# Graph attention, linear-attention mixing and a weighted feed-forward block with token ranking

A Trainium2 kernel in raw Bass, and a series of changes to it. Each change is traced through the code, then its result is given.

The kernel projects node tokens into a gather table, then walks over `NG` groups of 512 edges; GpSimd gathers source rows into the four-slot ring `G`, DVE forms logits, messages and one-hot matrices, PE sums messages per destination block in PSUM, and ACT takes the exponentials and the rescale factors. A running maximum is turned by PE, taken by DVE and spread back by PE through bank 5. Before the group loop, PE, ACT and DVE compute a context product and add the mixed tokens into `x`; after it, a feed-forward stage and a token ranking finish the layer. Each engine runs its own program, ordered by named semaphores, some of them seeded by `gp.sem_inc`, and by registers such as `n`, which on PE, ACT and DVE advances once per group.

## The inputs

The reference program's inputs, by name, type and shape:

~~~text
x: float32 [3125, 256]
src: int32 [50000]
dst: int32 [50000]
edge_weight: float32 [50000]
L0_gnn_W: float32 [4, 256, 64]
L0_gnn_a_src: float32 [4, 64, 1]
L0_gnn_a_dst: float32 [4, 64, 1]
L0_mix_W_qkv: float32 [256, 384]
L0_mix_W_out: float32 [128, 256]
L0_mix_b_out: float32 [256]
L0_ffn_attention_mask: float32 [8, 1, 1, 128]
L0_ffn_wr: float32 [256, 1]
L0_ffn_br: float32 [1]
L0_ffn_w1: float32 [256, 1024]
L0_ffn_b1: float32 [1024]
L0_ffn_w2: float32 [1024, 256]
L0_ffn_b2: float32 [256]
~~~

## The kernel

This version passes the check below. Parts that the changes do not touch are left out, as marked.

~~~python
from contextlib import ExitStack
import numpy as np
import concourse.bass as bass
from concourse import mybir
P = 128
F32 = mybir.dt.float32
BF16 = mybir.dt.bfloat16
I32 = mybir.dt.int32
U16 = mybir.dt.uint16
ALU = mybir.AluOpType
ACT = mybir.ActivationFunctionType
AX = mybir.AxisListType
HEADS, OUT_F = 4, 64
MIX_HEADS, DIM_HEAD = 4, 32
NEG_SLOPE, LN_EPS, DEN_EPS = 0.2, 1e-5, 1e-10
LOWEST = -3.0e38
TILES = 4
RING = 4
LISTS = 8
BODY = 5
def gps_layer(nc, x_in, src_in, dst_in, ew_in, gw_in, gas_in, gad_in, wqkv_in, wout_in, bout_in,
              wr_in, br_in, w1_in, b1_in, w2_in, b2_in, out):
    N, D = x_in.shape
    E = src_in.shape[0]
    NB = -(-N // P)
    REST = N - (NB - 1) * P
    HF = HEADS * OUT_F
    ROW = HF + HEADS
    QK = MIX_HEADS * DIM_HEAD
    ADV = HEADS + QK
    HW = ROW + ADV
    FF = w1_in.shape[1]
    FC = FF // P
    KC = D // P
    GE = TILES * P
    NG = -(-E // GE)
    EREST = E - (NG - 1) * GE
    PAD = GE - EREST
    PREST = EREST // TILES
    LOOPS = NG // LISTS
    KSEL = max(1, int(0.5 * N))
    KK = KSEL - 1 if KSEL > 1 else 1
    assert EREST % TILES == 0 and D == HF == 256 and NB % BODY == 0 and QK == P
    htab = nc.dram_tensor("htab", (NB * P, ROW), F32, kind="Internal").ap()
    dstu_d = nc.dram_tensor("dstu_d", (NG, GE), U16, kind="Internal").ap()
    dstm_d = nc.dram_tensor("dstm_d", (NG * GE,), I32, kind="Internal").ap()
    meta_d = nc.dram_tensor("meta_d", (NG, 3), I32, kind="Internal").ap()
    low_d = nc.dram_tensor("low_d", (NG, 1), I32, kind="Internal").ap()
    w_d = nc.dram_tensor("w_d", (NB, P), F32, kind="Internal").ap()
    with ExitStack() as ctx:
        def sb(name, shape, dt=F32):
            return ctx.enter_context(nc.sbuf_tensor(name, shape, dt))
        def sem(name):
            return ctx.enter_context(nc.semaphore(name))
        ps = ctx.enter_context(nc.psum_tensor("ps", [P, 8, 512], F32))
# ... lines 56 to 103 left out
        G = sb("G", [P, RING, TILES, ROW])
# ... lines 105 to 142 left out
        S = {}
        for name in ("constants_ready y_weighted gelu_table masks_ready k_padding_zero wqkv_loaded "
# ... lines 145 to 148 left out
                     "last_dst_loaded padding_loaded attn_dst_split kmax_steps k_exp ksum_steps ek_turned "
                     "ek_taken context_summed context_taken c2_multiplied c2_taken mix_multiplied mix_added "
                     "edge_max logit_sum logit_leaky logit_weighted max_turned running_max max_spread "
                     "max_copied exp_ready messages_ready columns_last columns_block attn_dst_last "
                     "attn_dst_block onehot_last onehot_block summed_last summed_block added_last added_block "
                     "added_first sums_split factor_last factor_block factor_first max_kept_first "
                     "max_kept_last max_kept_block final_factors denominator_steps x1_steps weight_ready "
                     "weights_turned weights_taken weights_stored weights_spread counted rank_steps xn2_added "
                     "xn2_ready xn2_turned xn2T_ready hidden_ready gelu_ready y_ready y_taken out_staged "
                     "split_steps acc_zeroed").split():
            S[name] = sem("s_" + name)
        s_x = [sem(f"ld_x{i}") for i in range(NB // BODY)]
        s_tab = [sem(f"s_tab{i}") for i in range(BODY)]
        s_list = [sem(f"s_list{i}") for i in range(LISTS)]
        s_g = [sem(f"gathered{i}") for i in range(RING)]
        s_out = [sem(f"s_out{i}") for i in range(4)]
        FIRST_BATCHES = ((0, 1), (1, BODY - 1))
        TURN_BANKS, MIX_BANKS = (3, 4, 6), (3, 4, 6, 7)
        WT_AT = 6
        DLP = 12
        block = ctx.enter_context(nc.Block())
        def groups(step, peeled=True):
            def run(eng):
                for q in range(LISTS if peeled else 0):
                    step(q, q)
                with eng.Fori(1, LOOPS - 1):
                    for q in range(LISTS):
                        step(None, q)
                for g in range((LOOPS - 1) * LISTS, NG):
                    step(g, g % LISTS)
            return run
        numbers = iter(range(1000))
        def registers(eng, *values):
            made = []
            for v in values:
                made.append(eng.alloc_register(name=f"r{next(numbers)}"))
                eng.reg_mov(made[-1], v)
            return made
        def load_ranges(eng, regs, cursor, slot):
            eng.load([r for k in range(2) for r in regs[slot + k]], meta[0:1, bass.ds(eng.snap(cursor, min_val=0, max_val=NG // 2 - 1) * 6, 6)])
            eng.reg_add(cursor, cursor, 1)
        def blocks_of(eng, regs, slot):
            return tuple(eng.snap(r, min_val=0, max_val=NB - 1) for r in regs[slot])
        @block.sync
        def _(sp):
            with nc.allow_non_contiguous_dma(reason="weights, edge columns"):
                full = (NG - 1) * GE
                def load_tokens(i):
                    lo = i * BODY
                    if i < NB // BODY - 1:
                        sp.dma_start(x[:, lo:lo + BODY, :], x_in[lo * P:(lo + BODY) * P, :].rearrange("(b p) c -> p b c", p=P)).then_inc(s_x[i], 16)
                    else:
                        sp.dma_start(x[:, lo:NB - 1, :], x_in[lo * P:(NB - 1) * P, :].rearrange("(b p) c -> p b c", p=P)).then_inc(s_x[i], 16)
                        sp.wait_ge(S["constants_ready"], 1)
                        sp.dma_start(x[0:REST, NB - 1, :], x_in[(NB - 1) * P:N, :]).then_inc(s_x[i], 16)
# ... lines 204 to 207 left out
                for which, array in enumerate((gas_in, gad_in)):
                    sp.dma_start(avec[:, which, :], array.rearrange("(a h) o b -> a (h o b)", a=1).to_broadcast([P, HF])).then_inc(S["a_loaded"], 16)
                for kc in range(KC):
                    sp.dma_start(wbig[:, kc, HW - QK:HW], wqkv_in[kc * P:(kc + 1) * P, 2 * QK:3 * QK]).then_inc(S["wqkv_loaded"], 16)
                    sp.dma_start(wqk[:, kc, :], wqkv_in[kc * P:(kc + 1) * P, 0:2 * QK]).then_inc(S["wqkv_loaded"], 16)
                load_tokens(1)
                sp.dma_start(boutb[:, :], bout_in.rearrange("(a d) -> a d", a=1).to_broadcast([P, D])).then_inc(S["b_out_loaded"], 16)
                sp.dma_start(dl[0:NG - 1, :], dst_in[0:full].rearrange("(g j) -> g j", j=GE)).then_inc(S["dst_loaded"], 16)
                sp.dma_start(dl[NG - 1:NG, 0:EREST], dst_in[full:E].rearrange("(g j) -> g j", g=1)).then_inc(S["dst_loaded"], 16)
# ... lines 217 to 231 left out
                def store_rows(t):
                    sp.wait_ge(S["rows_staged"], t + 1)
                    sp.dma_start(htab[t * P:(t + 1) * P, :], hst[:, t % BODY, :]).then_inc(s_tab[t % BODY], 16)
                m, row = registers(sp, 4, 0)
                def step(g, q):
                    if g is None or g >= LISTS:
                        sp.wait_ge(S["onehot_last"], m)
                        sp.sem_inc(S["sp_go"], 1)
                        sp.reg_add(m, m, 1)
                    r = sp.snap(row, min_val=0, max_val=NG - 2) if g is None else g
                    last = g == NG - 1
                    sp.dma_start(dstb[:, q, :], dstu_d[bass.ds(r, 1), :].to_broadcast([P, GE])).then_inc(s_list[q], 16)
                    sp.dma_start(dmr[:, q, :], dstm_d[bass.ds(r * GE, GE)].rearrange("(p k) -> p k", k=TILES)).then_inc(s_list[q], 16)
                    for tile, array in ((srcr, src_in), (wtr, ew_in), (dcr, dst_in)):
                        if last:
                            sp.dma_start(tile[0:PREST, q, :], array[full:E].rearrange("(p k) -> p k", k=TILES)).then_inc(s_list[q], 16)
                            sp.dma_start(tile[PREST:P, q, :], array[E - PAD:E].rearrange("(p k) -> p k", k=TILES)).then_inc(S["padding_loaded"], 16)
                        else:
                            sp.dma_start(tile[:, q, :], array[bass.ds(r * GE, GE)].rearrange("(p k) -> p k", k=TILES)).then_inc(s_list[q], 16)
                    sp.reg_add(row, row, 1)
# ... lines 252 to 267 left out
                sp.wait_ge(S["weights_stored"], 16)
                sp.dma_start(wrow, w_d.rearrange("(a b) p -> a (b p)", a=1).to_broadcast([P, NB * P])).then_inc(S["weights_spread"], 16)
                for t in range(NB):
                    rows = P if t < NB - 1 else REST
# ... lines 272 to 276 left out
        def _(gp):
            gp.memset(x[:, NB - 1, :], 0.0).then_inc(S["constants_ready"], 1)
            gp.memset(dlast[:, :], -1).then_inc(S["constants_ready"], 1)
            gp.memset(neg1[:, :], -1).then_inc(S["constants_ready"], 1)
            gp.iota(iota[:, :], [[1, P]], base=0, channel_multiplier=0, allow_small_or_imprecise_dtypes=True).then_inc(S["constants_ready"], 1)
            gp.iota(part[:, :], [[0, 1]], base=0, channel_multiplier=1, allow_small_or_imprecise_dtypes=True).then_inc(S["constants_ready"], 1)
            gp.iota(nodeid[:, :], [[P, NB]], base=0, channel_multiplier=1, allow_small_or_imprecise_dtypes=True).then_inc(S["constants_ready"], 1)
            gp.iota(blkbase[:, :], [[P, NB]], base=0, channel_multiplier=0, allow_small_or_imprecise_dtypes=True).then_inc(S["constants_ready"], 1)
            gp.memset(eps[:, :], LN_EPS).then_inc(S["constants_ready"], 1)
            gp.memset(ones[:, :], 1.0).then_inc(S["constants_ready"], 1)
            gp.memset(zrow[:, :], 0.0).then_inc(S["constants_ready"], 1)
            gp.memset(et[:, :, :], LOWEST).then_inc(S["constants_ready"], 1)
            gp.memset(Rlast[:, :], LOWEST).then_inc(S["constants_ready"], 1)
            gp.memset(fsc[:, :], 0.0).then_inc(S["constants_ready"], 1)
            gp.memset(ctxT[:, :], 0.0).then_inc(S["constants_ready"], 1)
            gp.memset(acc[:, :, :], 0.0).then_inc(S["acc_zeroed"], 1)
            for name, c in dict(attn_dst_last=1, logit_sum=1, logit_leaky=1, logit_weighted=1, edge_max=1, max_turned=2, running_max=2,
                                exp_ready=3, max_spread=3, max_copied=3, messages_ready=3, onehot_last=3, summed_last=4, factor_last=4,
                                max_kept_last=4, added_last=5, columns_block=1, attn_dst_block=1, onehot_block=1, summed_block=1,
                                added_block=1, factor_block=1, max_kept_block=1, added_first=1, factor_first=1, max_kept_first=1,
                                sums_split=2).items():
                gp.sem_inc(S[name], c)
            gp.wait_ge(S["b_out_loaded"], 16)
            for t in range(NB):
                if t == NB - BODY:
                    gp.wait_ge(S["tables_stored"], 80)
                    gp.tensor_tensor(iotab, iota[:, :].unsqueeze(1).to_broadcast([P, NB, P]), blkbase[:, :].unsqueeze(2).to_broadcast([P, NB, P]), ALU.add).then_inc(S["block_iota_ready"], 1)
                gp.wait_ge(S["xn_ready"], t + 1)
                gp.tensor_tensor(x[:, t, :], x[:, t, :], boutb[:, :], ALU.add).then_inc(S["b_out_added"], 1)
            for j in range(BODY):
                gp.wait_ge(s_tab[j], 16 * (NB // BODY))
            n, lists = registers(gp, 4, 0)
            def step(g, q):
                if q == 0:
                    gp.reg_add(lists, lists, 16 * 5)
                if g == NG - 1:
                    gp.wait_ge(S["padding_loaded"], 48)
                gp.wait_ge(s_list[q], lists)
                gp.sem_inc(S["gp_go"], 1)
                if g is None or g >= RING:
                    gp.wait_ge(S["messages_ready"], n)
                    gp.sem_inc(S["gp_go"], 1)
                    gp.reg_add(n, n, 1)
                for k in range(TILES):
                    gp.indirect_dma_start(G[:, q % RING, k, :], None, htab, bass.IndirectOffsetOnAxis(ap=srcr[:, q, k:k + 1], axis=0)).then_inc(s_g[q % RING], 16)
            groups(step)(gp)
            for t in range(NB):
                gp.wait_ge(S["xn2_ready"], t + 1)
                gp.tensor_tensor(x[:, t, :], x[:, t, :], acc[:, t, 0:D], ALU.add).then_inc(S["xn2_added"], 1)
            for t in range(NB):
                gp.wait_ge(S["y_taken"], t + 1)
# ... lines 328 to 332 left out
                gp.wait_ge(S["y_weighted"], t + 1)
                gp.tensor_tensor(ob[:, t % 4, :], ob[:, t % 4, :], x[:, t, :], ALU.add).then_inc(S["out_staged"], 1)
        @block.tensor
        def _(pe):
# ... lines 337 to 373 left out
            def add_dst(p, b, columns):
                for k in range(TILES):
                    for j in range(3):
                        m = pe.matmul(ps[:, p, 4 * k:4 * k + 4], ohT[:, columns, k:GE:TILES], ad3[:, bass.ds(b, 1), j, :].rearrange("p a h -> p (a h)"),
                                      start=False, stop=False, skip_group_check=True)
                return m
            def expand(q, ready):
                first, _, last = blocks_of(pe, regs, q)
                p = q % 2
                pe.matmul(ps[:, p, 0:16], zrow[:, 0:P], zrow[:, 0:16], start=True, stop=False, skip_group_check=True)
                with pe.If(first < last):
                    with pe.Fori(first, last) as b:
                        pe.reg_add(expanded, expanded, 1)
                        pe.wait_ge(S["columns_block"], expanded)
                        add_dst(p, b, 1).then_inc(S["attn_dst_block"], 1)
                pe.wait_ge(S["columns_last"], ready)
                add_dst(p, last, 0).then_inc(S["attn_dst_last"], 1)
            def turn(q, ready):
                pe.wait_ge(S["edge_max"], ready)
                pe.transpose(ps[0:1, 2, 0:P], rm[:, q % 2:q % 2 + 1], ident[:, :]).then_inc(S["max_turned"], 1)
            def spread(q, ready):
                pe.wait_ge(S["running_max"], ready)
                if ready is n:
                    pe.wait_ge(S["exp_ready"], n)
                pe.matmul(ps[:, 5, 0:1], ones[:, :], rg[:, q % 2:q % 2 + 1], start=True, stop=True).then_inc(S["max_spread"], 1)
            def add_messages(p, tiles=range(TILES)):
                for k in tiles:
                    m = pe.matmul(ps[:, 3 + p, 0:ROW], oh[:, p, k, :], msg[:, p, k, :], start=(k == 0), stop=(k == TILES - 1))
                return m
            def sums(q, between):
                _, start, last = blocks_of(pe, regs, q)
                p = q % 2
                pe.wait_ge(S["messages_ready"], n)
                pe.wait_ge(S["added_last"], n)
                with pe.If(start < last):
                    with pe.Fori(start, last) as b:
                        pe.wait_ge(S["added_block"], visited)
                        pe.reg_add(visited, visited, 1)
                        pe.wait_ge(S["onehot_block"], visited)
                        add_messages(p).then_inc(S["summed_block"], 1)
                pe.wait_ge(S["added_block"], visited)
                pe.wait_ge(S["onehot_last"], n)
                add_messages(p, [0])
                between()
                add_messages(p, range(1, TILES)).then_inc(S["summed_last"], 1)
            load_ranges(pe, regs, cursor, 0)
            load_ranges(pe, regs, cursor, 2)
            expand(0, 1)
            for t in range(NB + 2):
# ... lines 423 to 426 left out
                if t < NB:
# ... lines 428 to 430 left out
                    if t >= 3:
                        pe.wait_ge(S["ek_taken"], t - 2)
                    pe.transpose(ps[:, TURN_BANKS[t % 3], 0:P], kq[:, 0, t * P:(t + 1) * P], ident[:, :]).then_inc(S["ek_turned"], 1)
                if t >= 2:
                    u = t - 2
                    pe.wait_ge(S["ek_taken"], u + 1)
                    pe.matmul(ps[:, 7, 0:P], adv[:, u, HEADS:ADV], ekt[:, u % BODY, :], start=(u == 0), stop=(u == NB - 1)).then_inc(S["context_summed"], 1)
            spread(0, 3)
            turn(1, 3)
            expand(2, 3)
            pe.wait_ge(S["context_taken"], MIX_HEADS)
            pe.wait_ge(S["late_weights_loaded"], 16 * 9)
            pe.matmul(ps[:, 6, 0:D], ctxT[:, :], wout[:, :], start=True, stop=True).then_inc(S["c2_multiplied"], 1)
            pe.wait_ge(S["c2_taken"], 1)
            for t in range(NB):
                if t >= 4:
                    pe.wait_ge(S["mix_added"], t - 3)
                pe.matmul(ps[:, MIX_BANKS[t % 4], 0:D], kq[:, 1, t * P:(t + 1) * P], C2[:, :], start=True, stop=True).then_inc(S["mix_multiplied"], 1)
            pe.wait_ge(S["mix_added"], NB)
            def step(g, q):
                sums(q, lambda: spread(q + 1, n) if g is None or g + 1 < NG else None)
                if q % 2 == 1 and (g is None or g + 3 < NG):
                    load_ranges(pe, regs, cursor, (q + 3) % LISTS)
                if g is None or g + 2 < NG:
                    turn(q + 2, n)
                if g is None or g + 3 < NG:
                    expand((q + 3) % LISTS, n)
                pe.reg_add(n, n, 1)
            groups(step)(pe)
            def turn_tokens(t):
                pe.wait_ge(S["xn2_ready"], t + 1)
                if t >= 2:
                    pe.wait_ge(S["xn2T_ready"], t - 1)
                for kc in range(KC):
                    m = pe.transpose(ps[:, t % 2, kc * P:(kc + 1) * P], acc[:, t, kc * P:(kc + 1) * P], ident[:, :])
                m.then_inc(S["xn2_turned"], 1)
            def up(t):
                pe.wait_ge(S["xn2T_ready"], t + 1)
                for half in range(2):
                    if t >= 1:
                        pe.wait_ge(S["gelu_ready"], 2 * t - 1 + half)
                    for c in range(half * FC // 2, (half + 1) * FC // 2):
                        for kc in range(KC):
                            m = pe.matmul(ps[:, 2 + half, (c % 4) * P:(c % 4 + 1) * P], w1[:, kc, c * P:(c + 1) * P], xnT[:, t % BODY, kc, :],
                                          start=(kc == 0), stop=(kc == KC - 1))
                    m.then_inc(S["hidden_ready"], 1)
            def down(t):
                pe.wait_ge(S["gelu_ready"], 2 * t + 1)
                if t == 2:
                    pe.wait_ge(S["c2_taken"], 2)
                if t >= 3:
                    pe.wait_ge(S["y_taken"], t - 2)
                for c in range(FC):
                    if c == FC // 2:
                        pe.wait_ge(S["gelu_ready"], 2 * t + 2)
                    m = pe.matmul(ps[:, 4 + t % 3, 0:D], hT[:, t % 2, c, :], w2[:, c, :], start=(c == 0), stop=(c == FC - 1))
                m.then_inc(S["y_ready"], 1)
# ... lines 488 to 500 left out
        def _(act):
            act.wait_ge(S["constants_ready"], 15)
            def deviation(base, n, mvs):
                act.wait_ge(S["mean_var_ready"], mvs)
                act.activation(sd[:, base:base + n], mv[:, base:base + n, 1:2].rearrange("p a b -> p (a b)"), ACT.Sqrt, bias=eps[:, 0:1]).then_inc(S["deviation_ready"], 1)
            def evacuate_kq(t):
                act.wait_ge(S["kq_projected"], t + 1)
                act.activation(kq[:, :, t * P:(t + 1) * P], ps[:, 4 + t % 2, 0:2 * P].rearrange("p (c n) -> p c n", c=2), ACT.Copy).then_inc(S["kq_taken"], 1)
            deviation(0, BODY, BODY)
            for t in range(NB):
# ... lines 511 to 521 left out
            def exponentiate(i):
                lo, hi = i * BODY * P, min((i + 1) * BODY * P, N)
                act.activation(kq[:, 0, lo:hi], kq[:, 0, lo:hi], ACT.Exp, bias=kmax[:, 1:2], accum_out=ksums[:, i:i + 1]).then_inc(S["k_exp"], 1)
            act.wait_ge(S["kmax_steps"], 2)
            exponentiate(0)
            exponentiate(1)
            for t in range(NB):
# ... lines 529 to 531 left out
                if t >= BODY:
                    act.wait_ge(S["context_summed"], t - BODY + 1)
                act.activation(ekt[:, t % BODY, :], ps[:, TURN_BANKS[t % 3], 0:P], ACT.Copy).then_inc(S["ek_taken"], 1)
            act.wait_ge(S["ranges_loaded"], 32)
            n, n3, n5, copies, cursor, blocks, joined = registers(act, 4, 3, 5, 5, 0, 1, 1)
            regs = [registers(act, 0, 0, 0) for _ in range(LISTS)]
            def rescale(f, p, b, done, count, fdone):
                act.sem_inc(S["act_go"], 1)
                act.activation(f[:, p:p + 1], Rlast[:, bass.ds(b, 1)], ACT.Exp, bias=negR[:, p:p + 1]).then_inc(S[done], 1)
                act.wait_ge(S[done], count)
                act.sem_inc(S["act_go"], 1)
                act.activation(Rlast[:, bass.ds(b, 1)], Rsb[:, p:p + 1], ACT.Copy).then_inc(S[fdone], 1)
            def split_sums(q):
                first, start, _ = blocks_of(act, regs, q)
                with act.If(first < start):
                    act.wait_ge(S["summed_last"], n)
                    act.sem_inc(S["act_go"], 1)
                    before = act.snap(n, min_val=5, max_val=NG + 4) - 5
                    for half in range(2):
                        act.activation(parts[:, half, :], ps[:, 3 + q % 2, 0:ROW], ACT.Copy, scale=mask[:, half, bass.ds(before, 1)]).then_inc(S["sums_split"], 1)
            def step(g, q):
                p = q % 2
                if q % 2 == 0:
                    load_ranges(act, regs, cursor, q)
                first, start, last = blocks_of(act, regs, q)
                act.wait_ge(S["max_spread"], n)
                act.activation(negR[:, p:p + 1], ps[:, 5, 0:1], ACT.Copy, scale=-1.0).then_inc(S["max_copied"], 1)
                act.activation(Rsb[:, p:p + 1], ps[:, 5, 0:1], ACT.Copy).then_inc(S["max_copied"], 1)
                act.wait_ge(S["summed_last"], n3)
                act.wait_ge(S["max_copied"], copies)
                act.activation(msg[:, p, :, HF:ROW], et[:, p, 0:16].rearrange("p (k h) -> p k h", k=TILES), ACT.Exp, bias=negR[:, p:p + 1]).then_inc(S["exp_ready"], 1)
                act.wait_ge(S["added_last"], n)
                act.wait_ge(S["max_kept_last"], n)
                act.wait_ge(S["max_kept_first"], joined)
                act.sem_inc(S["act_go"], 1)
                if g != 0:
                    split_sums((q - 1) % LISTS)
                with act.If(start < last):
                    with act.Fori(start, last) as b:
                        act.wait_ge(S["added_block"], blocks)
                        act.wait_ge(S["max_kept_block"], blocks)
                        act.reg_add(blocks, blocks, 1)
                        rescale(fsc, p, b, "factor_block", blocks, "max_kept_block")
                with act.If(first < start):
                    act.reg_add(joined, joined, 1)
                    rescale(fscM, p, first, "factor_first", joined, "max_kept_first")
                act.wait_ge(S["added_block"], blocks)
                act.wait_ge(S["max_kept_block"], blocks)
                act.wait_ge(S["max_kept_first"], joined)
                rescale(fsc, p, last, "factor_last", n5, "max_kept_last")
                for r, by in ((n, 1), (n3, 1), (n5, 1), (copies, 2)):
                    act.reg_add(r, r, by)
            act.wait_ge(S["masks_ready"], 2)
            groups(step)(act)
            act.wait_ge(S["added_last"], n)
            split_sums((NG - 1) % LISTS)
            act.wait_ge(S["max_kept_last"], n)
            act.wait_ge(S["max_kept_block"], blocks)
            act.wait_ge(S["max_kept_first"], joined)
            act.activation(Fin[:, :], Rlast[:, :], ACT.Exp, bias=negR[:, (NG - 1) % 2:(NG - 1) % 2 + 1]).then_inc(S["final_factors"], 1)
            act.wait_ge(S["c2_multiplied"], 2)
            act.activation(b1[:, :], ps[:, 6, 0:FC], ACT.Copy).then_inc(S["c2_taken"], 1)
            def take_tokens(t):
                act.wait_ge(S["xn2_turned"], t + 1)
                if t >= BODY:
                    act.wait_ge(S["hidden_ready"], 2 * (t - BODY + 1))
                act.activation(xnT[:, t % BODY, :, :], ps[:, t % 2, 0:D].rearrange("p (c n) -> p c n", c=KC), ACT.Copy).then_inc(S["xn2T_ready"], 1)
            for base, n in FIRST_BATCHES:
                deviation(base, n, NB + base + n)
                if base == 0:
                    take_tokens(0)
            act.activation(negR[:, 0:1], eps[:, 0:1], ACT.Gelu_apprx_tanh).then_inc(S["gelu_table"], 1)
            for t in range(NB):
                if t + 1 < NB:
# ... lines 606 to 614 left out
                    deviation(BODY, NB - BODY, 2 * NB)
                if t == WT_AT:
                    act.wait_ge(S["weights_turned"], 1)
                    act.activation(wtT[:, :], ps[0:NB, 7, 0:P], ACT.Copy).then_inc(S["weights_taken"], 1)
        @block.vector
        def _(dve):
            dve.wait_ge(S["constants_ready"], 14)
            dve.tensor_scalar(ident[:, :], iota[:, :], part[:, 0:1], None, ALU.is_equal).then_inc(S["constants_ready"], 1)
            dve.tensor_scalar(tri[:, :], iota[:, :], part[:, 0:1], None, ALU.is_lt)
            def statistics(base, n, st0):
                for j in range(n):
                    dve.bn_stats(stats[:, j, :], x[:, base + j, :]).then_inc(S["stats_ready"], 1)
                dve.wait_ge(S["stats_ready"], st0 + n)
                for j in range(n):
                    dve.bn_aggr(mv[:, base + j, :], stats[:, j, :]).then_inc(S["mean_var_ready"], 1)
            def invert(base, n, k):
                dve.wait_ge(S["deviation_ready"], k)
                dve.reciprocal(rstd[:, base:base + n], sd[:, base:base + n]).then_inc(S["rstd_ready"], 1)
                dve.wait_ge(S["rstd_ready"], k)
            def normed(t):
                return dve.tensor_scalar(xn[:, t % BODY, :], x[:, t, :], mv[:, t, 0:1], rstd[:, t:t + 1], ALU.subtract, ALU.mult)
            def evacuate_h(t):
                dve.wait_ge(S["h_projected"], t + 1)
                if t >= BODY:
                    dve.wait_ge(s_tab[t % BODY], 16 * (t // BODY))
                dve.tensor_copy(hst[:, t % BODY, :], ps[:, 2 + t % 2, 0:ROW]).then_inc(S["rows_staged"], 1)
                dve.tensor_copy(adv[:, t, :], ps[:, 2 + t % 2, ROW:HW]).then_inc(S["attn_dst_v_taken"], 1)
            dve.wait_ge(s_x[0], 16)
            statistics(0, BODY, 0)
            dve.wait_ge(S["a_loaded"], 32)
            dve.wait_ge(S["w_loaded"], 32)
            for s in range(2):
                dve.tensor_tensor(aprod[:, s, :, :], wbig[:, :, 0:HF], avec[:, s:s + 1, :].to_broadcast([P, KC, HF]), ALU.mult).then_inc(S["w_times_a"], 1)
            dve.wait_ge(S["w_times_a"], 2)
            for s in range(2):
# ... lines 650 to 654 left out
            def one_block_statistics(t):
                if t % BODY == 0:
                    dve.wait_ge(s_x[t // BODY], 16 if t < NB - BODY else 32)
                    dve.wait_ge(S["mean_var_ready"], t)
                dve.bn_stats(stats[:, t % BODY, :], x[:, t, :]).then_inc(S["stats_ready"], 1)
                if t % BODY == BODY - 1:
                    dve.wait_ge(S["stats_ready"], t + 1)
                    for j in range(BODY):
                        dve.bn_aggr(mv[:, t + 1 - BODY + j, :], stats[:, j, :]).then_inc(S["mean_var_ready"], 1)
# ... lines 664 to 720 left out
            dve.wait_ge(S["ranges_loaded"], 32)
            dve.wait_ge(S["acc_zeroed"], 1)
            dve.tensor_scalar(mask[:, 0, :], low[:, :], part[:, 0:1], None, ALU.is_le).then_inc(S["masks_ready"], 1)
            dve.tensor_scalar(mask[:, 1, :], low[:, :], part[:, 0:1], None, ALU.is_gt).then_inc(S["masks_ready"], 1)
# ... lines 725 to 727 left out
                def of_last():
                    dve.tensor_scalar(ohT[:, 0, :], dstb[:, q, :], nodeid[:, bass.ds(last, 1)], None, ALU.is_equal).then_inc(S["columns_last"], 1)
# ... lines 730 to 746 left out
            def look_up(q):
                if q % 2 == 0:
                    load_ranges(dve, regs, cursor, q)
                if q == 0:
                    dve.reg_add(lists, lists, 16 * 5)
            def logits(q, ready, g=None):
                p = q % 2
                e = et[:, p, 0:16]
                e16 = e.rearrange("p (k h) -> p k h", k=TILES)
                def add():
                    if q % RING == 0:
                        dve.reg_add(rows, rows, 16 * TILES)
                    dve.wait_ge(s_g[q % RING], rows)
                    if g == NG - 1:
                        dve.wait_ge(S["padding_loaded"], 48)
                    dve.wait_ge(S["attn_dst_last"], ready)
                    dve.tensor_tensor(e16, ps[:, p, 0:16].rearrange("p (k h) -> p k h", k=TILES), G[:, q % RING, :, HF:ROW], ALU.add).then_inc(S["logit_sum"], 1)
                def leak():
                    dve.wait_ge(S["logit_sum"], ready)
                    dve.scalar_tensor_tensor(out=e, in0=e, scalar=NEG_SLOPE, in1=e, op0=ALU.mult, op1=ALU.max).then_inc(S["logit_leaky"], 1)
                def weight():
                    dve.wait_ge(S["logit_leaky"], ready)
                    dve.tensor_tensor(e16, e16, wtr[:, q, :].unsqueeze(2).to_broadcast([P, TILES, HEADS]), ALU.mult).then_inc(S["logit_weighted"], 1)
                def reduce():
                    dve.wait_ge(S["logit_weighted"], ready)
                    dve.tensor_reduce(rm[:, p:p + 1], e, AX.X, ALU.max).then_inc(S["edge_max"], 1)
                return add, leak, weight, reduce
            def group_max(q, ready):
                dve.wait_ge(S["max_turned"], ready)
                before = LOWEST if ready == 3 else rg[:, (q + 1) % 2:(q + 1) % 2 + 1]
                dve.tensor_scalar(rj[:, :], ps[0:1, 2, 0:P], before, LOWEST, ALU.max, ALU.max, accum_out=rg[:, q % 2:q % 2 + 1]).then_inc(S["running_max"], 1)
            def messages(q):
                p = q % 2
                dve.wait_ge(S["exp_ready"], n)
                ex = msg[:, p, :, HF:ROW].unsqueeze(3).to_broadcast([P, TILES, HEADS, OUT_F])
                dve.tensor_tensor(msg[:, p, :, 0:HF].rearrange("p k (h o) -> p k h o", h=HEADS),
                                  G[:, q % RING, :, 0:HF].rearrange("p k (h o) -> p k h o", h=HEADS), ex, ALU.mult).then_inc(S["messages_ready"], 1)
            def add_block(b, factor, sums, done):
                a = acc[:, bass.ds(b, 1), :].rearrange("p a c -> p (a c)")
                dve.scalar_tensor_tensor(out=a, in0=a, scalar=factor, in1=sums, op0=ALU.mult, op1=ALU.add).then_inc(S[done], 1)
            def one_hot(g, q, b, done):
                d = dlast[:, :] if g == NG - 1 else dcr[:, q, :]
                dve.tensor_tensor(oh[:, q % 2, :, :], iotab[:, bass.ds(b, 1), :].to_broadcast([P, TILES, P]), d.unsqueeze(2).to_broadcast([P, TILES, P]), ALU.is_equal).then_inc(S[done], 1)
            def add_last(q, between=lambda: None):
                first, start, last = blocks_of(dve, regs, q)
                p = q % 2
                total = ps[:, 3 + p, 0:ROW]
                dve.wait_ge(S["summed_last"], n)
                dve.wait_ge(S["factor_last"], n)
                dve.wait_ge(S["added_last"], n)
                dve.wait_ge(S["added_block"], visited)
                dve.sem_inc(S["dve_go"], 1)
                with dve.If(first < start):
                    dve.reg_add(joined, joined, 1)
                    dve.reg_add(parts_made, parts_made, 2)
                    dve.wait_ge(S["factor_first"], joined)
                    dve.wait_ge(S["sums_split"], parts_made)
                    dve.sem_inc(S["dve_go"], 1)
                    add_block(first, fscM[:, p:p + 1], parts[:, 0, :], "added_first")
                    between()
                    dve.wait_ge(S["added_first"], joined)
                    dve.sem_inc(S["dve_go"], 1)
                    add_block(last, fsc[:, p:p + 1], parts[:, 1, :], "added_last")
                with dve.Else():
                    add_block(last, fsc[:, p:p + 1], total, "added_last")
                    between()
            def visit(g, q, between):
# ... lines 814 to 825 left out
                        dve.wait_ge(S["summed_block"], visited)
                        dve.wait_ge(S["factor_block"], visited)
                        dve.sem_inc(S["dve_go"], 1)
                        add_block(b, fsc[:, q % 2:q % 2 + 1], ps[:, 3 + q % 2, 0:ROW], "added_block")
                    one_hot(g, q, last, "onehot_last")
                    if g is None or g + 1 < NG:
                        group_max(q + 1, n)
                    between()
                with dve.Else():
                    dve.tensor_tensor(oh[:, q % 2, :, :], iota[:, :].unsqueeze(1).to_broadcast([P, TILES, P]),
                                      dmr[:, q, :].unsqueeze(2).to_broadcast([P, TILES, P]), ALU.is_equal).then_inc(S["onehot_last"], 1)
                    if g is None or g + 1 < NG:
                        group_max(q + 1, n)
                    if g != 0:
                        add_last((q - 1) % LISTS, between)
                    else:
                        between()
            look_up(0)
            look_up(2)
# ... lines 845 to 851 left out
            columns(2, 3)
            dve.wait_ge(S["k_exp"], NB // BODY)
            dve.tensor_reduce(ksum[:, 0:1], ksums[:, :], AX.X, ALU.add).then_inc(S["ksum_steps"], 1)
            dve.wait_ge(S["ksum_steps"], 1)
            dve.reciprocal(ksum[:, 1:2], ksum[:, 0:1]).then_inc(S["ksum_steps"], 1)
            dve.wait_ge(S["context_summed"], NB)
            for h in range(MIX_HEADS):
                s = slice(h * DIM_HEAD, (h + 1) * DIM_HEAD)
                dve.tensor_copy(ctxT[s, s], ps[s, 7, s]).then_inc(S["context_taken"], 1)
            dve.wait_ge(S["c2_multiplied"], 1)
            dve.wait_ge(S["ksum_steps"], 2)
            dve.tensor_scalar(C2[:, :], ps[:, 6, 0:D], ksum[:, 1:2], float(DIM_HEAD) ** -0.5, ALU.mult, ALU.mult).then_inc(S["c2_taken"], 1)
            dve.wait_ge(S["b_out_added"], NB)
            for t in range(NB):
                dve.wait_ge(S["mix_multiplied"], t + 1)
                dve.tensor_tensor(x[:, t, :], ps[:, MIX_BANKS[t % 4], 0:D], x[:, t, :], ALU.add).then_inc(S["mix_added"], 1)
            def step(g, q):
                add, leak, weight, reduce = [lambda: None] * 4
                if g is None or g + 2 < NG:
                    add, leak, weight, reduce = logits((q + 2) % LISTS, n, g if g is None else g + 2)
                messages(q)
                if g is None or g + 3 < NG:
                    look_up((q + 3) % LISTS)
                visit(g, q, add)
                leak()
                if g is None or g + 3 < NG:
                    columns((q + 3) % LISTS, n, weight, reduce)
                else:
                    weight()
                    reduce()
                dve.reg_add(n, n, 1)
            dve.wait_ge(S["block_iota_ready"], 1)
            dve.wait_ge(S["last_dst_loaded"], 16)
            groups(step)(dve)
            add_last((NG - 1) % LISTS)
            dve.reg_add(n, n, 1)
            dve.wait_ge(S["added_last"], n)
            dve.wait_ge(S["added_block"], visited)
            dve.wait_ge(S["final_factors"], 1)
            fb = Fin[:, :].unsqueeze(2).to_broadcast([P, NB, HEADS])
            dve.tensor_tensor(rden[:, 0, :, :], acc[:, 0:NB, HF:ROW], fb, ALU.mult).then_inc(S["denominator_steps"], 1)
            dve.wait_ge(S["denominator_steps"], 1)
            dve.tensor_scalar(rden[:, 1, :, :], rden[:, 0, :, :], DEN_EPS, None, ALU.add).then_inc(S["denominator_steps"], 1)
            dve.wait_ge(S["denominator_steps"], 2)
            dve.reciprocal(rden[:, 0, :, :], rden[:, 1, :, :]).then_inc(S["denominator_steps"], 1)
# ... lines 897 to 899 left out
            def add_graph(base, n):
                for j in range(n):
                    t = base + j
                    r = rden[:, 1, t, :].unsqueeze(2).to_broadcast([P, HEADS, OUT_F])
                    dve.tensor_tensor(gsc[:, j, :].rearrange("p (h o) -> p h o", h=HEADS), acc[:, t, 0:HF].rearrange("p (h o) -> p h o", h=HEADS), r, ALU.mult).then_inc(S["x1_steps"], 1)
                dve.wait_ge(S["x1_steps"], 2 * base + n)
                for j in range(n):
                    t = base + j
                    dve.tensor_tensor(x[:, t, :], x[:, t, :], gsc[:, j, :], ALU.add).then_inc(S["x1_steps"], 1)
                dve.wait_ge(S["x1_steps"], 2 * (base + n))
                statistics(base, n, NB + base)
            def norm_tokens(t):
                dve.tensor_scalar(acc[:, t, 0:D], x[:, t, :], mv[:, t, 0:1], rstd[:, t:t + 1], ALU.subtract, ALU.mult).then_inc(S["xn2_ready"], 1)
            def weigh_tokens(t):
                dve.wait_ge(S["xn2_ready"], t + 1)
                if t:
                    dve.wait_ge(S["weight_ready"], t)
                dve.tensor_tensor_reduce(wprod[:, :], acc[:, t, 0:D], wrb[:, :], 1.0, brb[:, 0:1], ALU.mult, ALU.add, wtok[:, t:t + 1]).then_inc(S["weight_ready"], 1)
            def take_output(t):
                dve.wait_ge(S["y_ready"], t + 1)
                dve.wait_ge(S["xn2_added"], t + 1)
                dve.wait_ge(S["weight_ready"], t + 1)
                dve.tensor_tensor(acc[:, t, 0:D], ps[:, 4 + t % 3, 0:D], b2b[:, :], ALU.add).then_inc(S["y_taken"], 1)
            for k, (base, n) in enumerate(FIRST_BATCHES):
                add_graph(base, n)
# ... lines 925 to 938 left out
            def rank_tokens(t):
                wt = wtok[:, t:t + 1]
                lo, hi = t * P, min((t + 1) * P, N)
                if t:
                    dve.wait_ge(S["counted"], 3 * t)
                    dve.tensor_scalar(junk[:, 0:lo], wrow[:, 0:lo], wt, 0.0, ALU.is_ge, ALU.add, accum_out=cnt[:, t, 0:1]).then_inc(S["counted"], 1)
                else:
                    dve.memset(cnt[:, t, 0:1], 0.0).then_inc(S["counted"], 1)
# ... lines 947 to 962 left out
_INS = ["x", "src", "dst", "edge_weight", "L0_gnn_W", "L0_gnn_a_src", "L0_gnn_a_dst", "L0_mix_W_qkv", "L0_mix_W_out",
        "L0_mix_b_out", "L0_ffn_wr", "L0_ffn_br", "L0_ffn_w1", "L0_ffn_b1", "L0_ffn_w2", "L0_ffn_b2"]
def kernel(**inputs):
# ... lines 966 to 969 left out
    for name in _INS:
        a = np.ascontiguousarray(inputs[name])
        arrays[f"in_{name}"] = a
        args.append(nc.dram_tensor(f"in_{name}", a.shape, mybir.dt.from_np(a.dtype), kind="ExternalInput").ap())
    out = nc.dram_tensor("out_0", inputs["x"].shape, F32, kind="ExternalOutput").ap()
# ... lines 975 to 978 left out
~~~

## The check

Each version is built for the chip and then run in the instruction-level simulator with its race detector on. The run must end, and the outputs must be finite and agree with the reference within bounds. A version can fail by a data race (a PSUM bank conflict among them), a semaphore race, a deadlock, NaN or inf, wrong values, a read of memory that it has not written, or a refusal by the build. The simulator fills memory that was never written with NaN and refuses most reads of bytes that still belong to an earlier tile.

## Change 1, to the kernel above

~~~diff
--- before.py
+++ after.py
@@ -155,13 +155,15 @@
                      "max_kept_last max_kept_block final_factors denominator_steps x1_steps weight_ready "
                      "weights_turned weights_taken weights_stored weights_spread counted rank_steps xn2_added "
                      "xn2_ready xn2_turned xn2T_ready hidden_ready gelu_ready y_ready y_taken out_staged "
-                     "split_steps acc_zeroed").split():
+                     "split_steps acc_zeroed exp_columns iota_taken").split():
             S[name] = sem("s_" + name)
         s_x = [sem(f"ld_x{i}") for i in range(NB // BODY)]
         s_tab = [sem(f"s_tab{i}") for i in range(BODY)]
         s_list = [sem(f"s_list{i}") for i in range(LISTS)]
         s_g = [sem(f"gathered{i}") for i in range(RING)]
         s_out = [sem(f"s_out{i}") for i in range(4)]
+        exq = ps[:, 6, 384:384 + 8 * TILES].rearrange("p (s k h) -> p s k h", s=2, k=TILES)
+        iotap = ps[:, 7, 384:512]
         FIRST_BATCHES = ((0, 1), (1, BODY - 1))
         TURN_BANKS, MIX_BANKS = (3, 4, 6), (3, 4, 6, 7)
         WT_AT = 6
@@ -291,7 +293,7 @@
             gp.memset(ctxT[:, :], 0.0).then_inc(S["constants_ready"], 1)
             gp.memset(acc[:, :, :], 0.0).then_inc(S["acc_zeroed"], 1)
             for name, c in dict(attn_dst_last=1, logit_sum=1, logit_leaky=1, logit_weighted=1, edge_max=1, max_turned=2, running_max=2,
-                                exp_ready=3, max_spread=3, max_copied=3, messages_ready=3, onehot_last=3, summed_last=4, factor_last=4,
+                                exp_ready=3, exp_columns=3, max_spread=3, max_copied=3, messages_ready=3, onehot_last=3, summed_last=4, factor_last=4,
                                 max_kept_last=4, added_last=5, columns_block=1, attn_dst_block=1, onehot_block=1, summed_block=1,
                                 added_block=1, factor_block=1, max_kept_block=1, added_first=1, factor_first=1, max_kept_first=1,
                                 sums_split=2).items():
@@ -404,6 +406,7 @@
                 _, start, last = blocks_of(pe, regs, q)
                 p = q % 2
                 pe.wait_ge(S["messages_ready"], n)
+                pe.wait_ge(S["exp_columns"], n)
                 pe.wait_ge(S["added_last"], n)
                 with pe.If(start < last):
                     with pe.Fori(start, last) as b:
@@ -559,7 +562,9 @@
                 act.activation(Rsb[:, p:p + 1], ps[:, 5, 0:1], ACT.Copy).then_inc(S["max_copied"], 1)
                 act.wait_ge(S["summed_last"], n3)
                 act.wait_ge(S["max_copied"], copies)
-                act.activation(msg[:, p, :, HF:ROW], et[:, p, 0:16].rearrange("p (k h) -> p k h", k=TILES), ACT.Exp, bias=negR[:, p:p + 1]).then_inc(S["exp_ready"], 1)
+                e = et[:, p, 0:16].rearrange("p (k h) -> p k h", k=TILES)
+                act.activation(exq[:, p, :, :], e, ACT.Exp, bias=negR[:, p:p + 1]).then_inc(S["exp_ready"], 1)
+                act.activation(msg[:, p, :, HF:ROW], e, ACT.Exp, bias=negR[:, p:p + 1]).then_inc(S["exp_columns"], 1)
                 act.wait_ge(S["added_last"], n)
                 act.wait_ge(S["max_kept_last"], n)
                 act.wait_ge(S["max_kept_first"], joined)
@@ -621,6 +626,7 @@
             dve.wait_ge(S["constants_ready"], 14)
             dve.tensor_scalar(ident[:, :], iota[:, :], part[:, 0:1], None, ALU.is_equal).then_inc(S["constants_ready"], 1)
             dve.tensor_scalar(tri[:, :], iota[:, :], part[:, 0:1], None, ALU.is_lt)
+            dve.tensor_copy(iotap, iota[:, :]).then_inc(S["iota_taken"], 1)
             def statistics(base, n, st0):
                 for j in range(n):
                     dve.bn_stats(stats[:, j, :], x[:, base + j, :]).then_inc(S["stats_ready"], 1)
@@ -778,7 +784,7 @@
             def messages(q):
                 p = q % 2
                 dve.wait_ge(S["exp_ready"], n)
-                ex = msg[:, p, :, HF:ROW].unsqueeze(3).to_broadcast([P, TILES, HEADS, OUT_F])
+                ex = exq[:, p, :, :].unsqueeze(3).to_broadcast([P, TILES, HEADS, OUT_F])
                 dve.tensor_tensor(msg[:, p, :, 0:HF].rearrange("p k (h o) -> p k h o", h=HEADS),
                                   G[:, q % RING, :, 0:HF].rearrange("p k (h o) -> p k h o", h=HEADS), ex, ALU.mult).then_inc(S["messages_ready"], 1)
             def add_block(b, factor, sums, done):
@@ -832,7 +838,7 @@
                         group_max(q + 1, n)
                     between()
                 with dve.Else():
-                    dve.tensor_tensor(oh[:, q % 2, :, :], iota[:, :].unsqueeze(1).to_broadcast([P, TILES, P]),
+                    dve.tensor_tensor(oh[:, q % 2, :, :], iotap.unsqueeze(1).to_broadcast([P, TILES, P]),
                                       dmr[:, q, :].unsqueeze(2).to_broadcast([P, TILES, P]), ALU.is_equal).then_inc(S["onehot_last"], 1)
                     if g is None or g + 1 < NG:
                         group_max(q + 1, n)
@@ -881,6 +887,7 @@
                     reduce()
                 dve.reg_add(n, n, 1)
             dve.wait_ge(S["block_iota_ready"], 1)
+            dve.wait_ge(S["iota_taken"], 1)
             dve.wait_ge(S["last_dst_loaded"], 16)
             groups(step)(dve)
             add_last((NG - 1) % LISTS)
~~~

The change adds a PSUM copy of the exponentials, `exq`, for `messages` to read, gives the `msg` columns their own semaphore `exp_columns`, and has the one-hot read a PSUM copy `iotap`. Two things are to be checked: whether `iotap` keeps its values through every later write to bank 7, and whether the first groups' `exq` writes are ordered against the `C2` and mix matmuls in bank 6.

`ps` is `[P, 8, 512]` in fp32, so the second index selects a 2 KiB bank. `iotap` is columns 384 to 511 of bank 7. The context matmuls there write columns 0 to 127 and the mix matmuls 0 to 255. A group's first matmul clears written-bits, not data, so `iotap` keeps its values.

PE issues `spread(0, 3)`, `turn(1, 3)`, `expand(2, 3)`, then the `C2` matmul into columns 0 to 255 of bank 6. `spread(0, 3)` lifts `max_spread` from 3 to 4, ACT's first `n`. `summed_last` is seeded 4 against `n3` = 3, and two copies lift `max_copied` from 3 to `copies` = 5. ACT then writes `exq[:, 0, :, :]`, columns 384 to 399 of bank 6.

That write raises `exp_ready`, and the next activation raises `exp_columns`. PE first waits for group 0's counts in `sums`, and DVE for `exp_ready` in `messages`, both after the mix loop. The waits before `C2`, such as `context_taken`, precede these. The two writes are unordered on all partitions, and the PSUM page of the Trainium skill counts disjoint columns of one bank as a collision.

Verdict: it fails with a data race.

Result: the version failed with a data race.

~~~text
PsumBankConflict: PSUM bank conflict (core 0): PE WRITE(ps) and the earlier Activation WRITE(ps) both use PSUM bank 6, partitions 0-31, and nothing orders them: the earlier instruction is Activation instruction #88 and engine PE is only synchronized with Activation instructions through #85. Two engines may not access one 2048-byte PSUM bank within the same 32-partition quadrant at the same time, reads included and whether or not their bytes overlap (here partitions 0-127 on Activation and 0-127 on PE): the bank is one single-ported RAM per partition and the hardware does not arbitrate. On trn2 the NEFF runs to completion and NRT reports TRAINIUM_NC_ERROR_TYPE_PSUM_COLLISION (NRT_EXEC_COMPLETED_WITH_ERR, code 1004), a colliding read can return corrupted data and a colliding Activation or DVE write is mostly dropped; measured for every pairing of a PE write, an Activation read or write and a DVE read or write in one block, clean across quadrants and across banks. Order the two with a semaphore wait, or put them on different banks. (neuron-cc's scheduler fences such pairs, in a pass concourse does not run; Tile serializes the accesses to each PSUM bank.)
[cut]
~~~

## Change 2, to the kernel above

~~~diff
--- before.py
+++ after.py
@@ -155,15 +155,17 @@
                      "max_kept_last max_kept_block final_factors denominator_steps x1_steps weight_ready "
                      "weights_turned weights_taken weights_stored weights_spread counted rank_steps xn2_added "
                      "xn2_ready xn2_turned xn2T_ready hidden_ready gelu_ready y_ready y_taken out_staged "
-                     "split_steps acc_zeroed").split():
+                     "split_steps acc_zeroed iota_taken").split():
             S[name] = sem("s_" + name)
         s_x = [sem(f"ld_x{i}") for i in range(NB // BODY)]
         s_tab = [sem(f"s_tab{i}") for i in range(BODY)]
         s_list = [sem(f"s_list{i}") for i in range(LISTS)]
         s_g = [sem(f"gathered{i}") for i in range(RING)]
         s_out = [sem(f"s_out{i}") for i in range(4)]
+        exq = ps[:, 7, 256:256 + 8 * TILES].rearrange("p (s k h) -> p s k h", s=2, k=TILES)
+        iotap = ps[:, 7, 384:512]
         FIRST_BATCHES = ((0, 1), (1, BODY - 1))
-        TURN_BANKS, MIX_BANKS = (3, 4, 6), (3, 4, 6, 7)
+        TURN_BANKS, MIX_BANKS = (3, 4, 6), (3, 4, 6)
         WT_AT = 6
         DLP = 12
         block = ctx.enter_context(nc.Block())
@@ -443,9 +445,9 @@
             pe.matmul(ps[:, 6, 0:D], ctxT[:, :], wout[:, :], start=True, stop=True).then_inc(S["c2_multiplied"], 1)
             pe.wait_ge(S["c2_taken"], 1)
             for t in range(NB):
-                if t >= 4:
-                    pe.wait_ge(S["mix_added"], t - 3)
-                pe.matmul(ps[:, MIX_BANKS[t % 4], 0:D], kq[:, 1, t * P:(t + 1) * P], C2[:, :], start=True, stop=True).then_inc(S["mix_multiplied"], 1)
+                if t >= 3:
+                    pe.wait_ge(S["mix_added"], t - 2)
+                pe.matmul(ps[:, MIX_BANKS[t % 3], 0:D], kq[:, 1, t * P:(t + 1) * P], C2[:, :], start=True, stop=True).then_inc(S["mix_multiplied"], 1)
             pe.wait_ge(S["mix_added"], NB)
             def step(g, q):
                 sums(q, lambda: spread(q + 1, n) if g is None or g + 1 < NG else None)
@@ -559,7 +561,9 @@
                 act.activation(Rsb[:, p:p + 1], ps[:, 5, 0:1], ACT.Copy).then_inc(S["max_copied"], 1)
                 act.wait_ge(S["summed_last"], n3)
                 act.wait_ge(S["max_copied"], copies)
-                act.activation(msg[:, p, :, HF:ROW], et[:, p, 0:16].rearrange("p (k h) -> p k h", k=TILES), ACT.Exp, bias=negR[:, p:p + 1]).then_inc(S["exp_ready"], 1)
+                e = et[:, p, 0:16].rearrange("p (k h) -> p k h", k=TILES)
+                act.activation(msg[:, p, :, HF:ROW], e, ACT.Exp, bias=negR[:, p:p + 1])
+                act.activation(exq[:, p, :, :], e, ACT.Exp, bias=negR[:, p:p + 1]).then_inc(S["exp_ready"], 1)
                 act.wait_ge(S["added_last"], n)
                 act.wait_ge(S["max_kept_last"], n)
                 act.wait_ge(S["max_kept_first"], joined)
@@ -582,6 +586,7 @@
                 for r, by in ((n, 1), (n3, 1), (n5, 1), (copies, 2)):
                     act.reg_add(r, r, by)
             act.wait_ge(S["masks_ready"], 2)
+            act.wait_ge(S["iota_taken"], 1)
             groups(step)(act)
             act.wait_ge(S["added_last"], n)
             split_sums((NG - 1) % LISTS)
@@ -778,7 +783,7 @@
             def messages(q):
                 p = q % 2
                 dve.wait_ge(S["exp_ready"], n)
-                ex = msg[:, p, :, HF:ROW].unsqueeze(3).to_broadcast([P, TILES, HEADS, OUT_F])
+                ex = exq[:, p, :, :].unsqueeze(3).to_broadcast([P, TILES, HEADS, OUT_F])
                 dve.tensor_tensor(msg[:, p, :, 0:HF].rearrange("p k (h o) -> p k h o", h=HEADS),
                                   G[:, q % RING, :, 0:HF].rearrange("p k (h o) -> p k h o", h=HEADS), ex, ALU.mult).then_inc(S["messages_ready"], 1)
             def add_block(b, factor, sums, done):
@@ -832,7 +837,7 @@
                         group_max(q + 1, n)
                     between()
                 with dve.Else():
-                    dve.tensor_tensor(oh[:, q % 2, :, :], iota[:, :].unsqueeze(1).to_broadcast([P, TILES, P]),
+                    dve.tensor_tensor(oh[:, q % 2, :, :], iotap.unsqueeze(1).to_broadcast([P, TILES, P]),
                                       dmr[:, q, :].unsqueeze(2).to_broadcast([P, TILES, P]), ALU.is_equal).then_inc(S["onehot_last"], 1)
                     if g is None or g + 1 < NG:
                         group_max(q + 1, n)
@@ -858,13 +863,14 @@
             for h in range(MIX_HEADS):
                 s = slice(h * DIM_HEAD, (h + 1) * DIM_HEAD)
                 dve.tensor_copy(ctxT[s, s], ps[s, 7, s]).then_inc(S["context_taken"], 1)
+            dve.tensor_copy(iotap, iota[:, :]).then_inc(S["iota_taken"], 1)
             dve.wait_ge(S["c2_multiplied"], 1)
             dve.wait_ge(S["ksum_steps"], 2)
             dve.tensor_scalar(C2[:, :], ps[:, 6, 0:D], ksum[:, 1:2], float(DIM_HEAD) ** -0.5, ALU.mult, ALU.mult).then_inc(S["c2_taken"], 1)
             dve.wait_ge(S["b_out_added"], NB)
             for t in range(NB):
                 dve.wait_ge(S["mix_multiplied"], t + 1)
-                dve.tensor_tensor(x[:, t, :], ps[:, MIX_BANKS[t % 4], 0:D], x[:, t, :], ALU.add).then_inc(S["mix_added"], 1)
+                dve.tensor_tensor(x[:, t, :], ps[:, MIX_BANKS[t % 3], 0:D], x[:, t, :], ALU.add).then_inc(S["mix_added"], 1)
             def step(g, q):
                 add, leak, weight, reduce = [lambda: None] * 4
                 if g is None or g + 2 < NG:
@@ -881,6 +887,7 @@
                     reduce()
                 dve.reg_add(n, n, 1)
             dve.wait_ge(S["block_iota_ready"], 1)
+            dve.wait_ge(S["iota_taken"], 1)
             dve.wait_ge(S["last_dst_loaded"], 16)
             groups(step)(dve)
             add_last((NG - 1) % LISTS)
~~~

The change puts `exq` and `iotap` in bank 7, limits `MIX_BANKS` to three banks, and lets one `exp_ready` increment follow both exponentials. Two things are to be checked: whether `exp_ready`, raised by the `exq` activation alone, also covers the `msg` columns that `add_messages` reads, and whether bank 7 has no other writer or unordered access while `exq` and `iotap` are live.

The `msg` activation has no increment and stands directly ahead of the `exq` activation; each covers 16 elements per partition. The TensorE page of the Trainium skill calls ACT strict FIFO, so `exp_ready`, raised on completion of the second, follows the first. `messages` waits for it, and its multiply raises `messages_ready`, which PE awaits in `sums` before `add_messages`. The `msg` columns are covered.

In the printed lines, bank 7 first holds the context sums. DVE waits for `context_summed` at `NB`, copies them to `ctxT`, then writes `iotap`; ACT waits for `iota_taken` before group 0. The mix uses banks 3, 4 and 6, each freed by `mix_added` at `t - 2`.

Within group g, DVE reads `exq` in `messages` and `iotap` in the one-hot, both behind its `exp_ready` wait, hence after that group's `exq` write. PE awaits `messages_ready` and `onehot_last` before `between()` issues the next `spread`, and ACT awaits that `max_spread` before writing `exq` again. Every bank 7 access in the groups is ordered, and columns 256 to 287 and 384 to 511 are disjoint.

Verdict: it passes the check.

Result: the version passed the check.

## Change 3, to the kernel above

~~~diff
--- before.py
+++ after.py
@@ -155,13 +155,15 @@
                      "max_kept_last max_kept_block final_factors denominator_steps x1_steps weight_ready "
                      "weights_turned weights_taken weights_stored weights_spread counted rank_steps xn2_added "
                      "xn2_ready xn2_turned xn2T_ready hidden_ready gelu_ready y_ready y_taken out_staged "
-                     "split_steps acc_zeroed").split():
+                     "split_steps acc_zeroed exp_columns iota_taken").split():
             S[name] = sem("s_" + name)
         s_x = [sem(f"ld_x{i}") for i in range(NB // BODY)]
         s_tab = [sem(f"s_tab{i}") for i in range(BODY)]
         s_list = [sem(f"s_list{i}") for i in range(LISTS)]
         s_g = [sem(f"gathered{i}") for i in range(RING)]
         s_out = [sem(f"s_out{i}") for i in range(4)]
+        exq = ps[:, 6, 384:384 + 8 * TILES].rearrange("p (s k h) -> p s k h", s=2, k=TILES)
+        iotap = ps[:, 7, 384:512]
         FIRST_BATCHES = ((0, 1), (1, BODY - 1))
         TURN_BANKS, MIX_BANKS = (3, 4, 6), (3, 4, 6, 7)
         WT_AT = 6
@@ -291,7 +293,7 @@
             gp.memset(ctxT[:, :], 0.0).then_inc(S["constants_ready"], 1)
             gp.memset(acc[:, :, :], 0.0).then_inc(S["acc_zeroed"], 1)
             for name, c in dict(attn_dst_last=1, logit_sum=1, logit_leaky=1, logit_weighted=1, edge_max=1, max_turned=2, running_max=2,
-                                exp_ready=3, max_spread=3, max_copied=3, messages_ready=3, onehot_last=3, summed_last=4, factor_last=4,
+                                exp_ready=3, exp_columns=3, max_spread=3, max_copied=3, messages_ready=3, onehot_last=3, summed_last=4, factor_last=4,
                                 max_kept_last=4, added_last=5, columns_block=1, attn_dst_block=1, onehot_block=1, summed_block=1,
                                 added_block=1, factor_block=1, max_kept_block=1, added_first=1, factor_first=1, max_kept_first=1,
                                 sums_split=2).items():
@@ -621,6 +623,7 @@
             dve.wait_ge(S["constants_ready"], 14)
             dve.tensor_scalar(ident[:, :], iota[:, :], part[:, 0:1], None, ALU.is_equal).then_inc(S["constants_ready"], 1)
             dve.tensor_scalar(tri[:, :], iota[:, :], part[:, 0:1], None, ALU.is_lt)
+            dve.tensor_copy(iotap, iota[:, :]).then_inc(S["iota_taken"], 1)
             def statistics(base, n, st0):
                 for j in range(n):
                     dve.bn_stats(stats[:, j, :], x[:, base + j, :]).then_inc(S["stats_ready"], 1)
@@ -832,7 +835,7 @@
                         group_max(q + 1, n)
                     between()
                 with dve.Else():
-                    dve.tensor_tensor(oh[:, q % 2, :, :], iota[:, :].unsqueeze(1).to_broadcast([P, TILES, P]),
+                    dve.tensor_tensor(oh[:, q % 2, :, :], iotap.unsqueeze(1).to_broadcast([P, TILES, P]),
                                       dmr[:, q, :].unsqueeze(2).to_broadcast([P, TILES, P]), ALU.is_equal).then_inc(S["onehot_last"], 1)
                     if g is None or g + 1 < NG:
                         group_max(q + 1, n)
~~~

The change makes a PSUM copy `iotap` at the start of the vector program for the one-hot to read, and adds `exq`, never used, and `exp_columns`, never waited on. Two things are to be checked: whether the `iotap` write is ordered before the one-hot's read without a wait on `iota_taken`, and whether `iotap` keeps its values through the context and mix matmuls in bank 7.

The copy into `iotap` and the one-hot that reads it both run on DVE. Behind the copy, `statistics(0, BODY, 0)` queues five `bn_stats`, and DVE then waits for `stats_ready` at 5. DVE's queue is strict FIFO, so those five complete behind the copy. The one-hot in `visit` is issued past that wait, so the copy has landed without a wait on `iota_taken`.

`iotap` is columns 384 to 511 of bank 7. The context matmuls write columns 0 to 127 and the mix matmuls 0 to 255. Their `start=True` clears written-bits over the bank but leaves bytes they do not write, so DVE still reads 0 to 127 there.

The engines are also kept apart. `deviation(0, BODY, BODY)` makes ACT wait for `mean_var_ready` at 5, raised by `bn_aggr` behind the copy; ACT raises `ek_taken` later, and PE awaits `ek_taken` before each context matmul. DVE awaits `mix_multiplied` up to `NB` before the groups, where PE's printed matmuls use banks 0 to 5, and PE awaits each group's `onehot_last` before any later use of bank 7.

Verdict: it passes the check.

Result: the version passed the check.

## Change 4, on top of change 2

~~~diff
--- before.py
+++ after.py
@@ -783,7 +783,7 @@
             def messages(q):
                 p = q % 2
                 dve.wait_ge(S["exp_ready"], n)
-                ex = exq[:, p, :, :].unsqueeze(3).to_broadcast([P, TILES, HEADS, OUT_F])
+                ex = msg[:, p, :, HF:ROW].unsqueeze(3).to_broadcast([P, TILES, HEADS, OUT_F])
                 dve.tensor_tensor(msg[:, p, :, 0:HF].rearrange("p k (h o) -> p k h o", h=HEADS),
                                   G[:, q % RING, :, 0:HF].rearrange("p k (h o) -> p k h o", h=HEADS), ex, ALU.mult).then_inc(S["messages_ready"], 1)
             def add_block(b, factor, sums, done):
~~~

The change makes `messages` take the exponentials from the `msg` columns `HF:ROW` instead of from `exq`, which is still written. Two things are to be checked: whether the `msg` columns of slot `p` stay unchanged until `messages` has read them, and whether `exp_ready`, incremented by the `exq` activation alone, guarantees that the preceding activation's write to those columns has completed.

Group g uses slot `p = q % 2`, and ACT rewrites columns `HF:ROW` (256 to 259 of each tile) of that slot in group g + 2. There it waits for `summed_last` at `n3` = 3 + (g + 2) = 5 + g. The semaphore is seeded 4, so it reaches 5 + g when PE finishes the sums of group g, and PE had awaited that group's `messages_ready`. `messages` itself writes columns `0:HF` only. The columns stay unchanged until read.

The `msg` activation is queued directly ahead of the `exq` activation, with the same function and 16 elements per partition. The PSUM page of the Trainium skill states that ScalarE's queue is strict FIFO and that an engine-attached update fires on completion. `exp_ready` therefore rises with the `msg` write behind it, and `messages` waits for it at `n`.

That wait also keeps the one-hot's read of `iotap` after the same group's `exq` write in bank 7. The next `exq` write needs a `spread` that PE issues after awaiting `onehot_last`.

Verdict: it passes the check.

Result: the version passed the check.
